# A change to a kernel

A Trainium2 kernel in Tile for eight cores. Each change is traced through the code before it is run; then its result is given, and at the end why.

## The inputs

From the reference program:

~~~python
kernel_name = 'mk_conv_preact_d1_conv_nchw64_f793cb'
~~~

The reference program's inputs, by name, type and shape, before any split over the cores:

~~~text
x: bfloat16 [8, 64, 224, 224]
L0_conv_W_id: bfloat16 [64, 64, 3, 3]
L0_conv_b_id: bfloat16 [64]
L0_conv_W_dl: bfloat16 [64, 64]
L0_conv_b_dl: bfloat16 [64]
L0_conv_W_al: bfloat16 [64, 64]
L0_conv_b_al: bfloat16 [64]
L0_conv_W1_low: bfloat16 [4, 64]
L0_conv_W2_low: bfloat16 [64, 4]
L0_conv_W_dh: bfloat16 [192, 192]
L0_conv_b_dh: bfloat16 [192]
L0_conv_W_ah: bfloat16 [192, 192]
L0_conv_b_ah: bfloat16 [192]
L0_conv_W1_high: bfloat16 [12, 192]
L0_conv_W2_high: bfloat16 [192, 12]
L0_conv_W_enc: bfloat16 [64, 256, 3, 3]
L0_conv_b_enc: bfloat16 [64]
~~~

## The kernel

This version passes the check below.

~~~python
import numpy as np
import ml_dtypes
import concourse.bass as bass
import concourse.tile as tile
from concourse import mybir
from concourse.libnrt import (
    PhysicalAddress,
    get_dma_mask_from_physical,
    logical_to_physical_core_id,
)
BF = mybir.dt.bfloat16
F32 = mybir.dt.float32
ALU = mybir.AluOpType
ACTF = mybir.ActivationFunctionType
AX = mybir.AxisListType
NC = 8
H = W = 224
C = 64
RS = H // NC
HALF = RS // 2
NK = HALF // 2
GN_N = 2 * H * W
EPS = 1e-5
DEC_LO = [-0.07576571478927333, -0.02963552764599851, 0.49761866763201545, 0.8037387518059161, 0.29785779560527736, -0.09921954357684722, -0.012603967262037833, 0.0322231006040427]
DEC_HI = [-0.0322231006040427, -0.012603967262037833, 0.09921954357684722, 0.29785779560527736, -0.8037387518059161, 0.49761866763201545, 0.02963552764599851, -0.07576571478927333]
MX = [0, 0, 6, 0, 0, 1, 1, 4, 5, 1, 3, 0, 0, 0, 3, 2]
MY = [0, 1, 0, 5, 2, 0, 2, 0, 0, 6, 0, 4, 6, 3, 5, 2]
def input_shard_spec():
    return {}
def _dilate(f, d):
    g = np.zeros((len(f) - 1) * d + 1)
    g[::d] = f
    return g
def _tables():
    base = np.convolve(_dilate(DEC_LO, 1), _dilate(DEC_LO, 2))
    gL = np.convolve(base, _dilate(DEC_LO, 4))
    gH = np.convolve(base, _dilate(DEC_HI, 4))
    n = H
    circ = {}
    for name, g in (("L", gL), ("H", gH)):
        m = np.zeros((n, n))
        for k, v in enumerate(g):
            m[np.arange(n), (np.arange(n) + k) % n] += v
        circ[name] = m
    def basis(u):
        b = np.cos(np.pi * u * (np.arange(n) + 0.5) / n) / np.sqrt(n)
        return b * np.sqrt(2.0) if u != 0 else b
    bs = np.stack([basis(u * 32) for u in range(7)], axis=1)
    proj = np.concatenate([circ["L"].T @ bs, circ["H"].T @ bs], axis=1)
    f = np.zeros((NC, 80, 2, 2, 74))
    for r in range(NC):
        for q in range(40):
            for par in range(2):
                rel = 2 * q + par if q < 39 else -2 + par
                for g in range(2):
                    dst = f[r, 40 * g + q, par, g]
                    for rho in range(30):
                        k = rel + 1 - rho
                        row = RS * r - 1 + rho
                        if 0 <= k < len(gL) and 0 <= row < H:
                            dst[2 * rho] = gL[k]
                            dst[2 * rho + 1] = gH[k]
                    if 0 <= rel < RS:
                        dst[60:74] = proj[RS * r + rel]
    ind = np.zeros((NC, 10, 4, W))
    for r in range(NC):
        for t, row in enumerate((RS * r, RS * r + 5, RS * r + 5, RS * r + RS - 1)):
            for dy in range(3):
                for dx in range(3):
                    for w in range(W):
                        ind[r, dy * 3 + dx, t, w] = 0 <= row + dy - 1 < H and 0 <= w + dx - 1 < W
            ind[r, 9, t, :] = 1
    hm = np.ones((NC, 128, 2))
    hm[0, :, 0] = 0
    hm[NC - 1, :, 1] = 0
    wf = np.zeros((112, 2, 462))
    for h in range(2):
        rows = slice(112 * h, 112 * h + 112)
        wf[:, h, 0:224] = circ["L"].T[rows]
        wf[:, h, 224:448] = circ["H"].T[rows]
        wf[:, h, 448:462] = proj[rows]
    psum = proj.sum(axis=0)
    d8 = (np.outer(psum, psum) / NC).reshape(2, 7, 2, 7).transpose(0, 2, 1, 3).reshape(196)
    dsum = np.array([bs[:, MX[g]].sum() * bs[:, MY[g]].sum() for g in range(16)])
    mask = np.zeros((49, 256))
    cf = np.zeros((128, 420))
    for o in range(256):
        g = o // 4 if o < 64 else (o - 64) // 12
        mask[MX[g] * 7 + MY[g], o] = 1
        if o < 64:
            cf[o, 384] = dsum[g]
        else:
            cf[(o - 64) % 96, 385 + (o - 64) // 96] = dsum[g]
    cf[:, 0:128] = np.kron(np.eye(64), np.ones((2, 2))) / GN_N
    for i in range(2):
        for c in range(64):
            for j in range(2):
                cf[i * 64 + c, 128 + 128 * i + j * 64 + c] = 1
    cf[:, 387] = 1.0
    gains = {"L": gL.sum(), "H": gH.sum()}
    for half, hh in enumerate("LH"):
        for kt, ww in enumerate("LH"):
            cf[64 * half : 64 * half + 64, 388 + kt] = -gains[hh] * gains[ww]
    for p in range(9):
        cf[p, 390 + p] = 1.0
    for p in range(128):
        cf[p, 400 + p % 2] = 1.0
        cf[p, 402 + p % 4] = 1.0
    cg = np.zeros((64, 452))
    cg[:, 0:196] = d8[None, :]
    cg[0:49, 196:452] = mask
    bf = ml_dtypes.bfloat16
    return dict(
        pf=f.reshape(NC, 80, 296).astype(bf),
        pi=ind.reshape(NC, 10, 896).astype(bf),
        hm=hm.astype(np.float32),
        wf=wf.reshape(112, 924).astype(bf),
        cf=cf.astype(np.float32),
        cg=cg.astype(np.float32),
        cb=np.eye(128).astype(bf),
    )
def kernel(tc, ins, outs):
    nc = tc.nc
    P = {k.replace("L0_conv_", ""): v for k, v in ins.items()}
    x = ins["x"]
    out = outs[0]
    T = _tables()
    dram = {k: nc.inline_tensor(v, name="tab_" + k) for k, v in T.items()}
    groups = [list(range(NC))]
    PE = nc.tensor
    V = nc.vector
    S = nc.scalar
    G = nc.gpsimd
    ET = mybir.EngineType
    from contextlib import ExitStack
    with ExitStack() as es:
        es.enter_context(tc.manual_schedule(engines={ET.PE, ET.Activation, ET.DVE, ET.SP}))
        cp = es.enter_context(tc.sbuf_pool(name="cp", bufs=1))
        pA = es.enter_context(tc.psum_pool(name="pA", bufs=2))
        pB = es.enter_context(tc.psum_pool(name="pB", bufs=2))
        pC = es.enter_context(tc.psum_pool(name="pC", bufs=2))
        pid = nc.sync.partition_id()
        X = [cp.tile([128, 30, W], BF, name=f"X{p}") for p in range(4)]
        S1 = cp.tile([112, 2, 74, 64], BF, name="S1")
        bands = cp.tile([128, 30, 2, W], BF, name="bands")
        E = cp.tile([128, NK, 448], BF, name="E")
        cfT = cp.tile([128, 420], F32, name="cfT")
        cgT = cp.tile([64, 452], F32, name="cgT")
        cbT = cp.tile([128, 128], BF, name="cbT")
        pfT = cp.tile([80, 296], BF, name="pfT")
        indT = cp.tile([128, 4, W], BF, name="indT")
        hmT = cp.tile([128, 2], F32, name="hmT")
        wfT = cp.tile([112, 924], BF, name="wfT")
        junk = cp.tile([128, 8, W], BF, name="junk")
        x0s = ExitStack()
        x0p = x0s.enter_context(tc.sbuf_pool(name="x0p", bufs=1))
        x0 = x0p.tile([80, 32, 2, W], BF, name="x0")
        WidN = x0p.tile([64, 576], BF, name="WidN")
        WencN = x0p.tile([64, 2304], BF, name="WencN")
        WalN = cp.tile([64, 64], BF, name="WalN")
        WahN = x0p.tile([96, 2, 192], BF, name="WahN")
        WdlN = cp.tile([64, 64], BF, name="WdlN")
        WdhN = x0p.tile([96, 2, 192], BF, name="WdhN")
        W1lN = cp.tile([4, 64], BF, name="W1lN")
        W1hN = cp.tile([12, 192], BF, name="W1hN")
        W2lN = cp.tile([64, 4], BF, name="W2lN")
        W2hN = cp.tile([96, 2, 12], BF, name="W2hN")
        bvec = cp.tile([128, 8], BF, name="bvec")
        Bt = cp.tile([128, 64], BF, name="Bt")
        wz = cp.tile([128, 512], BF, name="wz")
        V.memset(wz[:], 0.0)
        V.memset(Bt[:], 0.0)
        V.memset(bvec[:], 0.0)
        V.memset(indT[:], 0.0)
        ident = cbT
        S.dma_start(out=cbT[:], in_=dram["cb"][:, :])
        S.dma_start(out=WencN[:], in_=P["W_enc"][:, :, :, :].rearrange("o c a b -> o (c a b)"))
        S.dma_start(out=WidN[:], in_=P["W_id"][:, :, :, :].rearrange("o c a b -> o (c a b)"))
        S.dma_start(out=WdlN[:], in_=P["W_dl"][:, :])
        S.dma_start(out=WdhN[:], in_=P["W_dh"][:, :].rearrange("(k p) c -> p k c", k=2))
        WencR = x0p.tile([64, 9, 256], BF, name="WencR")
        WidR = x0p.tile([64, 9, 64], BF, name="WidR")
        G.tensor_copy(WencR[:], WencN[:].rearrange("p (c t) -> p t c", t=9))
        G.tensor_copy(WidR[:], WidN[:].rearrange("p (c t) -> p t c", t=9))
        xv = x[:, :, :, :].rearrange("b c (r q two) w -> b r q c two w", r=NC, two=2)
        xr = x[:, :, :, :].rearrange("b c (r h) w -> b c r h w", r=NC)
        nb1 = (pid + 1) % NC
        nb2 = (pid + 2) % NC
        nb7 = (pid + 7) % NC
        def load_rows(p, a, b):
            nc.sync.dma_start(
                out=X[p][:, 1 + a : 1 + b, :],
                in_=xr[2 * p : 2 * p + 2, :, bass.ds(pid, 1), a:b].rearrange("b c o h w -> (b c) (o h) w"),
            )
        def load_halo(p):
            nc.sync.dma_start(
                out=X[p][:, 0:1, :],
                in_=xr[2 * p : 2 * p + 2, :, bass.ds(nb7, 1), 27:28].rearrange("b c o h w -> (b c) (o h) w"),
            )
            nc.sync.dma_start(
                out=X[p][:, 29:30, :],
                in_=xr[2 * p : 2 * p + 2, :, bass.ds(nb1, 1), 0:1].rearrange("b c o h w -> (b c) (o h) w"),
            )
        def load_x0(blk, lo, n, q0, c0, c1, eng=nc.sync):
            for g in range(2):
                eng.dma_start(
                    out=x0[40 * g + lo : 40 * g + lo + n, c0:c1, :, :],
                    in_=xv[0, bass.ds(blk, 1), q0 : q0 + n, 32 * g + c0 : 32 * g + c1].rearrange("o q c t w -> (o q) c t w"),
                )
        load_rows(0, 0, 14)
        load_rows(0, 14, 28)
        nc.sync.dma_start(out=pfT[0:80, :], in_=dram["pf"][bass.ds(pid, 1), :, :].rearrange("o p e -> (o p) e"))
        load_x0(nb7, 39, 1, 13, 0, 32)
        for c0, c1 in ((0, 9), (9, 21), (21, 32)):
            load_x0(pid, 0, 14, 0, c0, c1)
            load_x0(nb1, 14, 14, 0, c0, c1)
            load_x0(nb2, 28, 11, 0, c0, c1)
            if c0 == 0:
                nc.sync.dma_start(out=cfT[:], in_=dram["cf"][:, :])
        nc.sync.dma_start(out=wfT[:], in_=dram["wf"][:, :])
        nc.sync.dma_start(out=cgT[:], in_=dram["cg"][:, :])
        nc.sync.dma_start(out=hmT[:], in_=dram["hm"][bass.ds(pid, 1), :, :].rearrange("o p e -> (o p) e"))
        load_halo(0)
        nc.sync.dma_start(out=WalN[:], in_=P["W_al"][:, :])
        nc.sync.dma_start(out=WahN[:], in_=P["W_ah"][:, :].rearrange("(k p) c -> p k c", k=2))
        nc.sync.dma_start(out=indT[0:10], in_=dram["pi"][bass.ds(pid, 1), :, :].rearrange("o p (a b) -> (o p) a b", a=4))
        def load_pair(p):
            load_rows(p, 0, 14)
            load_rows(p, 14, 28)
            load_halo(p)
        load_pair(1)
        G.dma_start(out=W1lN[:], in_=P["W1_low"][:, :])
        G.dma_start(out=W1hN[:], in_=P["W1_high"][:, :])
        G.dma_start(out=W2lN[:], in_=P["W2_low"][:, :])
        G.dma_start(out=W2hN[:], in_=P["W2_high"][:, :].rearrange("(k p) c -> p k c", k=2))
        col = lambda nm, a, b: P[nm][a:b].rearrange("(p one) -> p one", one=1)
        G.dma_start(out=bvec[0:64, 1:2], in_=col("b_dl", 0, 64))
        G.dma_start(out=bvec[0:96, 2:3], in_=col("b_dh", 0, 96))
        G.dma_start(out=bvec[0:96, 3:4], in_=col("b_dh", 96, 192))
        G.dma_start(out=bvec[0:64, 0:1], in_=col("b_id", 0, 64))
        G.dma_start(out=bvec[64:128, 0:1], in_=col("b_id", 0, 64))
        G.dma_start(out=bvec[0:64, 4:5], in_=col("b_al", 0, 64))
        G.dma_start(out=bvec[0:96, 5:6], in_=col("b_ah", 0, 96))
        G.dma_start(out=bvec[0:96, 6:7], in_=col("b_ah", 96, 192))
        G.dma_start(out=Bt[9:10, :], in_=P["b_enc"][:].rearrange("(one p) -> one p", one=1))
        Gm = cfT[:, 0:128]
        Rm = [cfT[:, 128:256], cfT[:, 256:384]]
        DCOL = cfT[0:96, 384:387]
        ONE = cfT[:, 387:388]
        NGAIN = cfT[:, 388:390]
        I9 = cfT[0:9, 390:399]
        SEL2 = cfT[:, 400:402]
        SEL4 = cfT[:, 402:406]
        D8 = cgT[:, 0:196]
        MASK = cgT[0:49, 196:452]
        def warm(n):
            for _ in range(n):
                ps = pA.tile([128, 512], F32, name="psWm", tag="a")
                PE.matmul(ps[:], wz[:, 0:128], wz[:], start=True, stop=True)
        W1T = cp.tile([96, 3, 12], BF, name="W1T")
        W2T = cp.tile([12, 3, 96], BF, name="W2T")
        WdT = cp.tile([64, 4, 192], BF, name="WdT")
        Wt = cp.tile([128, 9, 64], BF, name="Wt")
        WencT = x0p.tile([96, 3, 9, 64], BF, name="WencT")
        id2 = cp.tile([128, 64], BF, name="id2")
        bv = cp.tile([128, 8], F32, name="bv")
        bdD = cp.tile([96, 3], F32, name="bdD")
        V.memset(W1T[:], 0.0)
        V.memset(W2T[:], 0.0)
        V.memset(WencT[64:96, 0], 0.0)
        spl = ((0, 5), (5, 9))
        banks = [(pA, "a"), (pA, "a"), (pB, "b0"), (pB, "b1"), (pC, "c"), (pC, "c"), (pB, "b0"), (pB, "b1")]
        rot = [0]
        def bank(name):
            pool, tag = banks[rot[0] % 8]
            rot[0] += 1
            return pool.tile([128, 8, 64], F32, name=name, tag=tag)
        def id_transposes(s):
            t0, t1 = spl[s]
            ps = bank("psW")
            for t in range(t0, t1):
                for hh in range(2):
                    PE.matmul(ps[64 * hh : 64 * hh + 64, t - t0, :], WidR[:, t, :], ident[0:64, 0:64], start=True, stop=True)
            S.copy(Wt[:, t0:t1], ps[:, 0 : t1 - t0, :])
        def enc_transposes(blk, s):
            k0, kn = ((0, 64), (64, 96), (160, 96))[blk]
            t0, t1 = spl[s]
            ps = bank("psE")
            for t in range(t0, t1):
                PE.matmul(ps[0:kn, t - t0, :], WencR[:, t, k0 : k0 + kn], ident[0:64, 0:64], start=True, stop=True)
            S.copy(WencT[0:kn, blk, t0:t1], ps[0:kn, 0 : t1 - t0, :])
        def wd_transposes():
            ps = pA.tile([128, 512], F32, name="psM", tag="a")
            PE.matmul(ps[0:64, 0:64], WdlN[:], ident[0:64, 0:64], start=True, stop=True)
            for k in range(2):
                PE.matmul(ps[0:64, 192 + 96 * k : 288 + 96 * k], WdhN[:, k, 0::3], ident[0:96, 0:96], start=True, stop=True)
            V.tensor_copy(WdT[:, 0, 0:64], ps[0:64, 0:64])
            V.tensor_copy(WdT[:, 1, :], ps[0:64, 192:384])
            ps = pA.tile([128, 512], F32, name="psM", tag="a")
            for b in range(1, 3):
                for k in range(2):
                    PE.matmul(ps[0:64, 192 * (b - 1) + 96 * k : 192 * (b - 1) + 96 * k + 96], WdhN[:, k, b::3], ident[0:96, 0:96], start=True, stop=True)
            V.tensor_copy(WdT[:, 2:4, :], ps[0:64, 0:384].rearrange("p (a b) -> p a b", a=2))
        def mlp_transposes():
            ps = pA.tile([128, 512], F32, name="psM", tag="a")
            PE.matmul(ps[0:64, 0:4], W1lN[:], ident[0:4, 0:4], start=True, stop=True)
            for k in range(2):
                PE.matmul(ps[0:96, 12 + 12 * k : 24 + 12 * k], W1hN[:, 96 * k : 96 * k + 96], ident[0:12, 0:12], start=True, stop=True)
            PE.matmul(ps[0:4, 64:128], W2lN[:], ident[0:64, 0:64], start=True, stop=True)
            for k in range(2):
                PE.matmul(ps[0:12, 128 + 96 * k : 224 + 96 * k], W2hN[:, k, :], ident[0:96, 0:96], start=True, stop=True)
            V.tensor_copy(W1T[0:64, 0, 0:4], ps[0:64, 0:4])
            V.tensor_copy(W1T[:, 1:3, :], ps[0:96, 12:36].rearrange("p (a b) -> p a b", a=2))
            V.tensor_copy(W2T[0:4, 0, 0:64], ps[0:4, 64:128])
            V.tensor_copy(W2T[:, 1:3, :], ps[0:12, 128:320].rearrange("p (a b) -> p a b", a=2))
        st = cp.tile([128, 4, 2], F32, name="st")
        sa = cp.tile([128, 4, 2], F32, name="sa")
        bn = cp.tile([128, 4, 14, 6], F32, name="bn")
        mv = cp.tile([128, 4, 3], F32, name="mv")
        def stat_v(p, q):
            V.bn_stats(bn[:, p, q], X[p][:, 1 + 2 * q : 3 + 2 * q, :].rearrange("p a b -> p (a b)"))
        def stat_a(p, na):
            src = X[p][:, 29 - na : 29, :]
            S.activation(junk[:, 0:na], src, ACTF.Square, accum_out=sa[:, p, 1:2])
            S.activation(junk[:, 0:na], src, ACTF.Identity, accum_out=sa[:, p, 0:1])
        def stat_end(p, na):
            nd = RS - na
            V.bn_aggr(mv[:, p, 0:2], bn[:, p, 0 : nd // 2])
            V.scalar_tensor_tensor(mv[:, p, 2:3], mv[:, p, 0:1], mv[:, p, 0:1], mv[:, p, 1:2], ALU.mult, ALU.add)
            if na:
                V.scalar_tensor_tensor(st[:, p, 0:1], mv[:, p, 0:1], float(nd * W), sa[:, p, 0:1], ALU.mult, ALU.add)
                V.scalar_tensor_tensor(st[:, p, 1:2], mv[:, p, 2:3], float(nd * W), sa[:, p, 1:2], ALU.mult, ALU.add)
            else:
                V.tensor_scalar(st[:, p, :], mv[:, p, 0:3:2], float(nd * W), None, ALU.mult)
        def allgather(dst, src):
            with tc.collective(replica_groups=groups, sems=1, shared_outs=[dst]) as cc:
                inc = cc.remote_dma_broadcast_einops(dst, src, remote_sem=cc.sems[0], repeat="R v e -> S (R v) e")
                cc.wait_inc(cc.sems[0], inc, acquire=[dst])
        def exchange(p0, n):
            nv = 2 * n
            ps = pC.tile([128, 512], F32, name="psX", tag="c")
            PE.matmul(ps[0:nv, 0:128], st[:, p0 : p0 + n, :].rearrange("p a b -> p (a b)"), Gm, start=True, stop=True)
            mine = cp.tile([nv, 128], F32, name=f"mine{p0}")
            V.tensor_copy(mine[:], ps[0:nv, 0:128])
            every = cp.tile([8 * nv, 128], F32, name=f"every{p0}")
            allgather(every[:], mine[:])
            return every
        mean = cp.tile([128, 5], F32, name="mean")
        rstd = cp.tile([128, 5], F32, name="rstd")
        sdv = cp.tile([128, 5], F32, name="sdv")
        shift = cp.tile([128, 5], F32, name="shift")
        cbias = cp.tile([128, 2, 4], F32, name="cbias")
        Wc = cp.tile([128, 4, 64], BF, name="Wc")
        edge = cp.tile([128, 4, 4], F32, name="edge")
        dummy = cp.tile([1, 1], F32, name="dummy")
        oneb = cp.tile([128, 1], BF, name="oneb")
        def affine(ps, cols, n, after=None):
            src = ps[:, 0 : 2 * n].rearrange("p (a b) -> p a b", b=2)
            sc = cp.tile([128, 2, n], F32, name=f"sc{cols.start}")
            dm = mean[:, cols]
            V.tensor_copy(dm, src[:, :, 0])
            V.tensor_tensor(sc[:, 0], dm, dm, ALU.mult)
            V.tensor_tensor(sc[:, 1], src[:, :, 1], sc[:, 0], ALU.subtract)
            V.tensor_scalar(sc[:, 1], sc[:, 1], 0.0, EPS, ALU.max, ALU.add)
            S.activation(sdv[:, cols], sc[:, 1], ACTF.Sqrt)
            if after:
                after()
            V.reciprocal(rstd[:, cols], sdv[:, cols])
            V.scalar_tensor_tensor(shift[:, cols], dm, -1.0, rstd[:, cols], ALU.mult, ALU.mult)
        def fold(p0, n):
            sl = slice(p0, p0 + n)
            ps2 = pC.tile([128, 512], F32, name="psR2", tag="c")
            for i in range(2):
                PE.matmul(ps2[:, 4 * i : 4 * i + n], Rm[i], mean[:, sl], start=True, stop=True)
            V.tensor_scalar(cbias[:, :, sl], ps2[:, 0:8].rearrange("p (a b) -> p a b", a=2)[:, :, 0:n], bv[:, 0:1], None, ALU.add)
            for p in range(p0, p0 + n):
                V.scalar_tensor_tensor(Wc[:, p, :], id2[:], sdv[:, p : p + 1], Wt[:, 4, :], ALU.mult, ALU.add)
        def norm_halo(p):
            for e in range(2):
                V.tensor_tensor(edge[:, p, 2 * e : 2 * e + 1], rstd[:, p : p + 1], hmT[:, e : e + 1], ALU.mult)
                V.tensor_tensor(edge[:, p, 2 * e + 1 : 2 * e + 2], shift[:, p : p + 1], hmT[:, e : e + 1], ALU.mult)
                row = 29 * e
                V.tensor_scalar(X[p][:, row, :], X[p][:, row, :], edge[:, p, 2 * e : 2 * e + 1], edge[:, p, 2 * e + 1 : 2 * e + 2], ALU.mult, ALU.add)
        def norm(p, a, b):
            V.tensor_scalar(X[p][:, a:b, :], X[p][:, a:b, :], rstd[:, p : p + 1], shift[:, p : p + 1], ALU.mult, ALU.add)
        fv = pfT[:].rearrange("p (a b) -> p a b", a=2)
        S1e = [S1[:, h].rearrange("p k (g c) -> p c g k", g=2) for h in range(2)]
        ev = [0]
        def step1(c0, n):
            for h in range(2):
                ps = pB.tile([128, 512], F32, name="ps1", tag=f"b{ev[0] % 2}")
                for ci in range(n):
                    for par in range(2):
                        PE.matmul(
                            ps[0:112, 148 * ci : 148 * ci + 148],
                            x0[:, c0 + ci, par, 112 * h : 112 * h + 112],
                            fv[:, par, :],
                            start=par == 0,
                            stop=par == 1,
                        )
                eng = S.copy if ev[0] % 2 else V.tensor_copy
                eng(S1e[h][:, c0 : c0 + n], ps[0:112, 0 : 148 * n].rearrange("p (c g k) -> p c g k", g=2, k=74))
                ev[0] += 1
        bsh = cp.tile([128, 2, 3], F32, name="bsh")
        scl = cp.tile([128, 3], F32, name="scl")
        def step2(rho, both=False):
            ps = pC.tile([128, 512], F32, name="ps2", tag="c")
            for h in range(2):
                PE.matmul(ps[:, 0:448], S1[:, h, 2 * rho : 2 * rho + 2, :].rearrange("p a b -> p (a b)"), wfT[:, 462 * h : 462 * h + 448], start=h == 0, stop=h == 1)
            e = 1 if rho == 0 else 2 if rho == 29 else 0
            for kt in range(2):
                src = ps[:, 224 * kt : 224 * kt + 224]
                if both and kt:
                    V.tensor_scalar(bands[:, rho, kt, :], src, scl[:, e : e + 1], bsh[:, kt, e : e + 1], ALU.mult, ALU.add)
                else:
                    S.activation(bands[:, rho, kt, :], src, ACTF.Identity, bias=bsh[:, kt, e : e + 1], scale=scl[:, e : e + 1])
        rng = {0: (slice(1, 224), slice(0, 223)), 1: (slice(0, 224), slice(0, 224)), 2: (slice(0, 223), slice(1, 224))}
        taps = [4, 1, 7, 0, 3, 6, 2, 5, 8]
        Weff = cp.tile([128, 2, 9, 64], BF, name="Weff")
        lk = cp.tile([128, 448], F32, name="lk")
        def enc(k):
            ps = pA.tile([128, 2, W], F32, name="psEn", tag="a")
            for n, (kt, t) in enumerate([(kt, t) for kt in range(2) for t in taps]):
                dy, dx = divmod(t, 3)
                oc, ic = rng[dx]
                for j in range(2):
                    r0 = 14 * j + 2 * k + dy
                    PE.matmul(ps[64 * j : 64 * j + 64, :, oc], Weff[:, kt, t, :], bands[:, r0 : r0 + 2, kt, ic], start=n == 0, stop=False)
            for j in range(2):
                t0 = 0 if (j == 0 and k == 0) else 2 if (j == 1 and k == NK - 1) else 1
                PE.matmul(ps[64 * j : 64 * j + 64], Bt[:], indT[:, t0 : t0 + 2, :], start=False, stop=True)
            pf = ps[:].rearrange("p a b -> p (a b)")
            S.activation(lk[:], pf, ACTF.Copy, scale=0.01)
            V.tensor_tensor(E[:, k, :], pf, lk[:], ALU.max)
        def conv(k, p, pt=None, n0=0, n1=9):
            if pt is None:
                pt = [pB.tile([128, 512], F32, name=f"pt{i}", tag=f"b{i}") for i in range(2)]
            for n, t in list(enumerate(taps))[n0:n1]:
                dy, dx = divmod(t, 3)
                oc, ic = rng[dx]
                for j in range(2):
                    for i in range(2):
                        r0 = 14 * j + 2 * k + dy
                        hs = slice(64 * i, 64 * i + 64)
                        w = Wc[hs, p, :] if t == 4 else Wt[hs, t, :]
                        PE.matmul(
                            pt[i][64 * j : 64 * j + 64, 0:448].rearrange("p (a b) -> p a b", a=2)[:, :, oc],
                            w,
                            X[p][hs, r0 : r0 + 2, ic],
                            start=n == 0,
                            stop=n == 8,
                        )
            return pt
        def evict(k, p, pt, stage, pp):
            for i in range(2):
                V.scalar_tensor_tensor(stage[:, pp, i, :], pt[i][:, 0:448], cbias[:, i, p : p + 1], E[:, k, :], ALU.add, ALU.add)
        S.activation(dummy[:], wz[0:1, 0:1], ACTF.Sqrt)
        warm(13)
        for blk in range(3):
            for sp in range(2):
                enc_transposes(blk, sp)
            warm(1)
        id_transposes(0)
        warm(1)
        id_transposes(1)
        NA = 8
        for q in range(5):
            stat_v(0, q)
        V.tensor_copy(id2[0:64, :], ident[0:64, 0:64])
        V.tensor_copy(id2[64:128, :], ident[64:128, 64:128])
        for q in range(5, 10):
            stat_v(0, q)
        stat_a(0, NA)
        stat_end(0, NA)
        warm(8)
        step1(0, 3)
        warm(1)
        step1(3, 3)
        ev0 = exchange(0, 1)
        warm(1)
        step1(6, 3)
        wd_transposes()
        mlp_transposes()
        warm(1)
        for c0 in (9, 12, 15):
            step1(c0, 3)
            warm(1)
        V.tensor_copy(oneb[:], ONE)
        V.tensor_copy(bv[:], bvec[:])
        V.tensor_tensor(bdD[:], bv[0:96, 1:4], DCOL, ALU.mult)
        psd = pC.tile([128, 512], F32, name="psd", tag="c")
        PE.matmul(psd[:, 0:2], ev0[:], SEL2[0:16, :], start=True, stop=True)
        PE.matmul(psd[0:64, 2:4], ev0[:, 0:64], SEL2[0:16, :], start=True, stop=True)
        PE.matmul(psd[64:128, 2:4], ev0[:, 0:64], SEL2[0:16, :], start=True, stop=True)
        src = psd[:, 0:4].rearrange("p (a b) -> p a b", b=2)
        sc = cp.tile([128, 2, 2], F32, name="sc0")
        c5 = slice(0, 5, 4)
        step1(18, 3)
        V.tensor_copy(mean[:, c5], src[:, :, 0])
        V.tensor_tensor(sc[:, 0], mean[:, c5], mean[:, c5], ALU.mult)
        V.tensor_tensor(sc[:, 1], src[:, :, 1], sc[:, 0], ALU.subtract)
        V.tensor_scalar(sc[:, 1], sc[:, 1], 0.0, EPS, ALU.max, ALU.add)
        S.activation(sdv[:, c5], sc[:, 1], ACTF.Sqrt)
        warm(1)
        step1(21, 3)
        warm(1)
        m0, a0 = mean[:, 4:5], rstd[:, 4:5]
        V.reciprocal(rstd[:, c5], sdv[:, c5])
        WdS = cp.tile([64, 4, 192], BF, name="WdS")
        nm0 = cp.tile([64, 1], F32, name="nm0")
        V.tensor_scalar(nm0[:], mean[0:64, 4:5], -1.0, None, ALU.mult)
        V.tensor_copy(scl[:, 0:1], a0)
        step1(24, 3)
        V.tensor_scalar(WdS[:, 0, 0:64], WdT[:, 0, 0:64], rstd[0:64, 4:5], None, ALU.mult)
        V.tensor_scalar(WdS[:, 1:4, :], WdT[:, 1:4, :], rstd[0:64, 4:5], None, ALU.mult)
        warm(1)
        step1(27, 3)
        for e in range(2):
            V.tensor_tensor(scl[:, 1 + e : 2 + e], a0, hmT[:, e : e + 1], ALU.mult)
        step1(30, 2)
        for kt in range(2):
            V.tensor_scalar(bsh[:, kt, :], scl[:], m0, NGAIN[:, kt : kt + 1], ALU.mult, ALU.mult)
        S.activation(dummy[:], wz[0:1, 0:1], ACTF.Sigmoid)
        V.scalar_tensor_tensor(shift[:, 0:1], mean[:, 0:1], -1.0, rstd[:, 0:1], ALU.mult, ALU.mult)
        norm_halo(0)
        psz = pC.tile([128, 512], F32, name="psz", tag="c")
        psz4 = psz[0:64, 0:196].rearrange("p (h a u v) -> p h a u v", h=2, a=2, u=7)
        for hu in range(2):
            for u in range(7):
                for h in range(2):
                    PE.matmul(
                        psz4[:, hu, :, u, :],
                        S1[:, h, 60 + 7 * hu + u, :],
                        wfT[:, 462 * h + 448 : 462 * h + 462],
                        start=h == 0,
                        stop=h == 1,
                    )
        zg = cp.tile([64, 4, 49], BF, name="zg")
        V.scalar_tensor_tensor(zg[:].rearrange("p a b -> p (a b)"), D8, nm0[:], psz[0:64, 0:196], ALU.mult, ALU.add)
        step2(0)
        psp = pA.tile([128, 512], F32, name="psp", tag="a")
        PE.matmul(psp[0:49, 0:64], zg[:, 0, :], WdS[:, 0, 0:64], start=True, stop=True)
        for b in range(3):
            PE.matmul(psp[0:49, 64:256], zg[:, 1 + b, :], WdS[:, 1 + b, :], start=b == 0, stop=b == 2)
        pm = x0p.tile([49, 256], BF, name="pm")
        V.tensor_tensor(pm[:], psp[0:49, 0:256], MASK, ALU.mult)
        step2(1)
        psy = pA.tile([128, 512], F32, name="psy", tag="a")
        PE.matmul(psy[0:1, 0:256], oneb[0:49, :], pm[:], start=True, stop=True)
        ymine = x0p.tile([1, 256], BF, name="ymine")
        V.tensor_copy(ymine[:], psy[0:1, 0:256])
        yall = cp.tile([8, 256], BF, name="yall")
        allgather(yall[:], ymine[:])
        for rho in (2, 3, 14):
            step2(rho, True)
        step2(15)
        fold(0, 1)
        warm(1)
        psq = pA.tile([128, 512], F32, name="psq", tag="a")
        for k, o0 in enumerate((0, 64, 160)):
            PE.matmul(psq[0:96, k : k + 1], yall[:, o0 : o0 + 96], oneb[0:8, :], start=True, stop=True)
        yv = cp.tile([96, 3], BF, name="yv")
        V.tensor_tensor(yv[:], psq[0:96, 0:3], bdD[:], ALU.add)
        V.memset(X[2][0:1, 1, 0:2], 0.0)
        V.memset(X[2][0:1, 15, 0:2], 0.0)
        load_pair(2)
        load_pair(3)
        warm(1)
        psh = pA.tile([128, 512], F32, name="psh", tag="a")
        PE.matmul(psh[0:12, 0:1], W1T[:, 0, :], yv[:, 0:1], start=True, stop=True)
        for k in range(2):
            PE.matmul(psh[0:12, 1:2], W1T[:, 1 + k, :], yv[:, 1 + k : 2 + k], start=k == 0, stop=k == 1)
        hid = cp.tile([12, 2], BF, name="hid")
        V.tensor_scalar(hid[:], psh[0:12, 0:2], 0.0, None, ALU.max)
        warm(1)
        pss = pA.tile([128, 512], F32, name="pss", tag="a")
        PE.matmul(pss[0:96, 0:1], W2T[:, 0, :], hid[:, 0:1], start=True, stop=True)
        for k in range(2):
            PE.matmul(pss[0:96, 1 + k : 2 + k], W2T[:, 1 + k, :], hid[:, 1:2], start=True, stop=True)
        sg = cp.tile([96, 3], F32, name="sg")
        S.activation(sg[:], pss[0:96, 0:3], ACTF.Sigmoid)
        norm(0, 1, 4)
        norm(0, 14, 18)
        sWl = x0p.tile([64, 64], BF, name="sWl")
        sWh = x0p.tile([96, 2, 192], BF, name="sWh")
        sba = x0p.tile([96, 3, 9], BF, name="sba")
        V.tensor_scalar(sWl[:], WalN[:], sg[0:64, 0:1], None, ALU.mult)
        for k in range(2):
            V.tensor_scalar(sWh[:, k], WahN[:, k], sg[:, 1 + k : 2 + k], None, ALU.mult)
        step2(16, True)
        step2(17, True)
        for blk in range(3):
            S.activation(sba[:, blk], bv[0:96, 4 + blk : 5 + blk].to_broadcast([96, 9]), ACTF.Copy, scale=sg[:, blk : blk + 1])
        for kt in range(2):
            for s, (t0, t1) in enumerate(spl):
                ps = (pC if kt else pA).tile([128, 8, 64], F32, name="psF", tag="c" if kt else "a")
                if kt == 0:
                    PE.matmul(ps[0:64, 0 : t1 - t0, :], sWl[:], WencT[0:64, 0, t0:t1, :], start=True, stop=True)
                    hb = ((64, 1),)
                else:
                    hb = ((0, 0), (64, 2))
                for p0, b in hb:
                    for k in range(2):
                        PE.matmul(ps[p0 : p0 + 64, 0 : t1 - t0, :], sWh[:, k, b::3], WencT[:, 1 + k, t0:t1, :], start=k == 0, stop=k == 1)
                (S.copy if s else V.tensor_copy)(Weff[:, kt, t0:t1], ps[:, 0 : t1 - t0, :])
        b9 = x0p.tile([9, 9, 64], F32, name="b9")
        for t0, t1 in spl:
            ps9 = pB.tile([128, 8, 64], F32, name="ps9", tag="b0" if t0 else "b1")
            for blk in range(3):
                PE.matmul(ps9[0:9, 0 : t1 - t0, :], sba[:, blk, :], WencT[:, blk, t0:t1, :], start=blk == 0, stop=blk == 2)
            V.tensor_tensor(b9[:, t0:t1], ps9[0:9, 0 : t1 - t0, :], I9[:, t0:t1].rearrange("p (a one) -> p a one", one=1).to_broadcast([9, t1 - t0, 64]), ALU.mult)
        with nc.allow_low_precision("bias row"):
            V.tensor_reduce(Bt[0:9, :], b9[:].rearrange("p t o -> p o t"), AX.X, ALU.add)
        pools = {}
        ov = out[:, :, :, :].rearrange("b o (r j k) w -> r j o b (k w)", r=NC, j=2)
        nship = [0]
        def ship(k, b0, n, stage):
            nb = 2 * n
            land = pools["lnd"].tile([128, 7, 4, 448], BF, name="land")
            inc = sum(
                get_dma_mask_from_physical(logical_to_physical_core_id(r, 0), logical_to_physical_core_id(0, 0)).bit_count()
                for r in range(1, NC)
            )
            with tc.collective(
                replica_groups=groups, sems=1, shared_outs=[land[:]], alternate_barrier_sems=True, stream=f"ship{nship[0] % 2}"
            ) as cc:
                nship[0] += 1
                for arm in tc.SwitchCoreId([ET.Pool, ET.SP], n=128):
                    lg = arm.logical
                    r = lg % NC
                    if r == 0:
                        cc.wait_entry_barrier(synchronizes=[land[:]])
                        cc.wait_inc(cc.sems[0], inc, acquire=[land[:]])
                        for rr in range(NC):
                            for j in range(2):
                                src = (
                                    stage[64 * j : 64 * j + 64, 0:n].rearrange("p a b e -> p (a b) e")
                                    if rr == 0
                                    else land[64 * j : 64 * j + 64, rr - 1, 0:nb]
                                )
                                nc.sync.dma_start(
                                    out=ov[rr, j, :, b0 : b0 + nb, 448 * k : 448 * k + 448],
                                    in_=src,
                                )
                    else:
                        tgt = PhysicalAddress.from_phys(logical_to_physical_core_id(lg - r, arm.node_id_4), node_id=arm.node_id_4)
                        mask = get_dma_mask_from_physical(arm.pa.phys, tgt.phys)
                        cc.remote_dma(
                            land[:, r - 1, 0:nb].rearrange("p a e -> p (a e)"),
                            stage[:, 0:n].rearrange("p a b e -> p (a b e)"),
                            remote_sem=cc.sems[0],
                            pid=tgt.pnc,
                            routing_id=tgt.rid,
                            dma_engine_mask=mask,
                        )
        def new_stage():
            return pools["stg"].tile([128, 2, 2, 448], BF, name="stage")
        norm(0, 4, 14)
        norm(0, 18, 29)
        x0s.close()
        pools["stg"] = es.enter_context(tc.sbuf_pool(name="stg", bufs=3))
        pools["lnd"] = es.enter_context(tc.sbuf_pool(name="lnd", bufs=2))
        for q in range(3):
            stat_v(1, q)
        enc(0)
        pt = conv(0, 0)
        stage = new_stage()
        evict(0, 0, pt, stage, 0)
        ship(0, 0, 1, stage)
        S.activation(dummy[:], wz[0:1, 0:1], ACTF.Sqrt)
        for q in range(3, 10):
            stat_v(1, q)
        stat_a(1, NA)
        stat_end(1, NA)
        for rho in (4, 5, 18, 19):
            step2(rho)
        ev1 = exchange(1, 1)
        enc(1)
        psr = pC.tile([128, 512], F32, name="psr", tag="c")
        PE.matmul(psr[:, 0:2], ev1[:], SEL2[0:16, :], start=True, stop=True)
        affine(psr, slice(1, 2), 1)
        fold(1, 1)
        norm_halo(1)
        norm(1, 1, 29)
        pt = conv(0, 1)
        stage = new_stage()
        evict(0, 1, pt, stage, 0)
        ship(0, 2, 1, stage)
        state = dict(enc=1, step2=1)
        def chunk(k, hh, mid=None):
            stage = new_stage()
            for pp in range(2):
                pt = conv(k, 2 * hh + pp)
                evict(k, 2 * hh + pp, pt, stage, pp)
                if pp == 0 and mid:
                    mid()
            ship(k, 4 * hh, 2, stage)
        def nxt(k):
            for rho in (2 * k + 2, 2 * k + 3, 2 * k + 16, 2 * k + 17):
                if rho < 14 or rho > 17:
                    step2(rho)
            enc(k)
        def stats23(p):
            for q in range(10):
                stat_v(p, q)
            stat_a(p, NA)
            stat_end(p, NA)
        chunk(1, 0, lambda: nxt(2))
        stats23(2)
        chunk(2, 0, lambda: nxt(3))
        stats23(3)
        ev2 = exchange(2, 2)
        chunk(3, 0)
        psr = pC.tile([128, 512], F32, name="psr", tag="c")
        PE.matmul(psr[:, 0:4], ev2[:], SEL4[0:32, :], start=True, stop=True)
        affine(psr, slice(2, 4), 2)
        fold(2, 2)
        for p in (2, 3):
            norm_halo(p)
            norm(p, 1, 29)
        chunk(0, 1, lambda: nxt(4))
        chunk(1, 1)
        chunk(4, 0, lambda: nxt(5))
        chunk(2, 1)
        chunk(5, 0, lambda: nxt(6))
        chunk(3, 1)
        chunk(6, 0)
        chunk(4, 1)
        chunk(5, 1)
        chunk(6, 1)
~~~

## The check

Each version is built for the chip and then run in the instruction-level simulator with its race detector on. The run must end, and the outputs must be finite and agree with the reference within bounds. A version can fail by a data race, a semaphore race, a deadlock, NaN or inf, wrong values, a read of memory that it has not written, or a refusal by the build. The simulator fills memory that was never written with NaN and refuses most reads of bytes that still belong to an earlier tile. Tile gives a tile its slot at its first write; tiles of one tag take their slots in the order in which the code first writes them, while other ready work may be reordered; a deadlock over slots is found when the kernel is built.

## Change 1, to the kernel above

~~~diff
--- before.py
+++ after.py
@@ -180,8 +180,6 @@
         S.dma_start(out=WdhN[:], in_=P["W_dh"][:, :].rearrange("(k p) c -> p k c", k=2))
         WencR = x0p.tile([64, 9, 256], BF, name="WencR")
         WidR = x0p.tile([64, 9, 64], BF, name="WidR")
-        G.tensor_copy(WencR[:], WencN[:].rearrange("p (c t) -> p t c", t=9))
-        G.tensor_copy(WidR[:], WidN[:].rearrange("p (c t) -> p t c", t=9))
         xv = x[:, :, :, :].rearrange("b c (r q two) w -> b r q c two w", r=NC, two=2)
         xr = x[:, :, :, :].rearrange("b c (r h) w -> b c r h w", r=NC)
         nb1 = (pid + 1) % NC
@@ -269,6 +267,8 @@
         V.memset(W2T[:], 0.0)
         V.memset(WencT[64:96, 0], 0.0)
         spl = ((0, 5), (5, 9))
+        V.tensor_copy(WencR[:], WencN[:].rearrange("p (c t) -> p t c", t=9))
+        S.copy(WidR[:], WidN[:].rearrange("p (c t) -> p t c", t=9))
         banks = [(pA, "a"), (pA, "a"), (pB, "b0"), (pB, "b1"), (pC, "c"), (pC, "c"), (pB, "b0"), (pB, "b1")]
         rot = [0]
         def bank(name):
@@ -294,13 +294,13 @@
             PE.matmul(ps[0:64, 0:64], WdlN[:], ident[0:64, 0:64], start=True, stop=True)
             for k in range(2):
                 PE.matmul(ps[0:64, 192 + 96 * k : 288 + 96 * k], WdhN[:, k, 0::3], ident[0:96, 0:96], start=True, stop=True)
-            V.tensor_copy(WdT[:, 0, 0:64], ps[0:64, 0:64])
-            V.tensor_copy(WdT[:, 1, :], ps[0:64, 192:384])
+            S.copy(WdT[:, 0, 0:64], ps[0:64, 0:64])
+            S.copy(WdT[:, 1, :], ps[0:64, 192:384])
             ps = pA.tile([128, 512], F32, name="psM", tag="a")
             for b in range(1, 3):
                 for k in range(2):
                     PE.matmul(ps[0:64, 192 * (b - 1) + 96 * k : 192 * (b - 1) + 96 * k + 96], WdhN[:, k, b::3], ident[0:96, 0:96], start=True, stop=True)
-            V.tensor_copy(WdT[:, 2:4, :], ps[0:64, 0:384].rearrange("p (a b) -> p a b", a=2))
+            S.copy(WdT[:, 2:4, :], ps[0:64, 0:384].rearrange("p (a b) -> p a b", a=2))
         def mlp_transposes():
             ps = pA.tile([128, 512], F32, name="psM", tag="a")
             PE.matmul(ps[0:64, 0:4], W1lN[:], ident[0:4, 0:4], start=True, stop=True)
@@ -309,10 +309,8 @@
             PE.matmul(ps[0:4, 64:128], W2lN[:], ident[0:64, 0:64], start=True, stop=True)
             for k in range(2):
                 PE.matmul(ps[0:12, 128 + 96 * k : 224 + 96 * k], W2hN[:, k, :], ident[0:96, 0:96], start=True, stop=True)
-            V.tensor_copy(W1T[0:64, 0, 0:4], ps[0:64, 0:4])
-            V.tensor_copy(W1T[:, 1:3, :], ps[0:96, 12:36].rearrange("p (a b) -> p a b", a=2))
-            V.tensor_copy(W2T[0:4, 0, 0:64], ps[0:4, 64:128])
-            V.tensor_copy(W2T[:, 1:3, :], ps[0:12, 128:320].rearrange("p (a b) -> p a b", a=2))
+            mlp_ps.append(ps)
+        mlp_ps = []
         st = cp.tile([128, 4, 2], F32, name="st")
         sa = cp.tile([128, 4, 2], F32, name="sa")
         bn = cp.tile([128, 4, 14, 6], F32, name="bn")
@@ -404,7 +402,8 @@
         bsh = cp.tile([128, 2, 3], F32, name="bsh")
         scl = cp.tile([128, 3], F32, name="scl")
         def step2(rho, both=False):
-            ps = pC.tile([128, 512], F32, name="ps2", tag="c")
+            pool, tag = (pC, "c") if not both or rho % 2 else (pB, f"b{rho // 2 % 2}")
+            ps = pool.tile([128, 512], F32, name="ps2", tag=tag)
             for h in range(2):
                 PE.matmul(ps[:, 0:448], S1[:, h, 2 * rho : 2 * rho + 2, :].rearrange("p a b -> p (a b)"), wfT[:, 462 * h : 462 * h + 448], start=h == 0, stop=h == 1)
             e = 1 if rho == 0 else 2 if rho == 29 else 0
@@ -461,33 +460,33 @@
                 enc_transposes(blk, sp)
             warm(1)
         id_transposes(0)
+        id_transposes(1)
         warm(1)
-        id_transposes(1)
-        NA = 8
-        for q in range(5):
-            stat_v(0, q)
-        V.tensor_copy(id2[0:64, :], ident[0:64, 0:64])
-        V.tensor_copy(id2[64:128, :], ident[64:128, 64:128])
-        for q in range(5, 10):
+        wd_transposes()
+        warm(2)
+        mlp_transposes()
+        warm(2)
+        NA = 6
+        for q in range(11):
             stat_v(0, q)
         stat_a(0, NA)
         stat_end(0, NA)
-        warm(8)
+        V.tensor_copy(W1T[0:64, 0, 0:4], mlp_ps[0][0:64, 0:4])
+        V.tensor_copy(W1T[:, 1:3, :], mlp_ps[0][0:96, 12:36].rearrange("p (a b) -> p a b", a=2))
+        V.tensor_copy(W2T[0:4, 0, 0:64], mlp_ps[0][0:4, 64:128])
+        V.tensor_copy(W2T[:, 1:3, :], mlp_ps[0][0:12, 128:320].rearrange("p (a b) -> p a b", a=2))
         step1(0, 3)
         warm(1)
         step1(3, 3)
         ev0 = exchange(0, 1)
         warm(1)
-        step1(6, 3)
-        wd_transposes()
-        mlp_transposes()
-        warm(1)
-        for c0 in (9, 12, 15):
-            step1(c0, 3)
-            warm(1)
+        V.tensor_copy(id2[0:64, :], ident[0:64, 0:64])
+        V.tensor_copy(id2[64:128, :], ident[64:128, 64:128])
         V.tensor_copy(oneb[:], ONE)
         V.tensor_copy(bv[:], bvec[:])
         V.tensor_tensor(bdD[:], bv[0:96, 1:4], DCOL, ALU.mult)
+        for c0 in (6, 9, 12, 15, 18):
+            step1(c0, 3)
         psd = pC.tile([128, 512], F32, name="psd", tag="c")
         PE.matmul(psd[:, 0:2], ev0[:], SEL2[0:16, :], start=True, stop=True)
         PE.matmul(psd[0:64, 2:4], ev0[:, 0:64], SEL2[0:16, :], start=True, stop=True)
@@ -495,15 +494,12 @@
         src = psd[:, 0:4].rearrange("p (a b) -> p a b", b=2)
         sc = cp.tile([128, 2, 2], F32, name="sc0")
         c5 = slice(0, 5, 4)
-        step1(18, 3)
         V.tensor_copy(mean[:, c5], src[:, :, 0])
         V.tensor_tensor(sc[:, 0], mean[:, c5], mean[:, c5], ALU.mult)
         V.tensor_tensor(sc[:, 1], src[:, :, 1], sc[:, 0], ALU.subtract)
         V.tensor_scalar(sc[:, 1], sc[:, 1], 0.0, EPS, ALU.max, ALU.add)
         S.activation(sdv[:, c5], sc[:, 1], ACTF.Sqrt)
-        warm(1)
         step1(21, 3)
-        warm(1)
         m0, a0 = mean[:, 4:5], rstd[:, 4:5]
         V.reciprocal(rstd[:, c5], sdv[:, c5])
         WdS = cp.tile([64, 4, 192], BF, name="WdS")
@@ -513,7 +509,6 @@
         step1(24, 3)
         V.tensor_scalar(WdS[:, 0, 0:64], WdT[:, 0, 0:64], rstd[0:64, 4:5], None, ALU.mult)
         V.tensor_scalar(WdS[:, 1:4, :], WdT[:, 1:4, :], rstd[0:64, 4:5], None, ALU.mult)
-        warm(1)
         step1(27, 3)
         for e in range(2):
             V.tensor_tensor(scl[:, 1 + e : 2 + e], a0, hmT[:, e : e + 1], ALU.mult)
~~~

### Trace

1. Hunks in order.
   - Hunk 1 removes the two `G.tensor_copy` writes of `WencR` and `WidR`.
   - Hunk 2 writes them again after the `WencT` memset, `WencR` on V and `WidR` on S.
   - Hunk 3 moves the three `WdT` evictions from V to S (pool `pA`, tag "a").
   - Hunk 4 drops the `W1T`/`W2T` evictions from `mlp_transposes` and keeps the PSUM tile in `mlp_ps`.
   - Hunk 5 sends `step2(rho, True)` with even rho to `pB`, tag b0 or b1.
   - Hunk 6 reorders the opening: `wd_transposes` and `mlp_transposes` move early, `NA` goes from 8 to 6, `stat_v(0, q)` runs for q in range(11), the evictions come from `mlp_ps[0]`, and the `id2`, `oneb`, `bv`, `bdD` writes and several `step1` and `warm` calls move.
   - Hunks 7 and 8 delete `step1(18, 3)` at its old place and some warms.

2. `WencR` and `WidR`: does anything read them before the new writes? The readers are `enc_transposes` and `id_transposes`, called after `warm(13)`, later in the code than both copies. The sources `WencN` and `WidN` are filled by `S.dma_start` earlier. `WencN` is [64, 2304] = 256 x 9, and its view "p t c" is [64, 9, 256], equal to `WencR`. `WidN` is [64, 576] = 64 x 9 and matches [64, 9, 64]. Both copies are SBUF to SBUF in bf16, legal on V and S. Tile supplies the DMA wait and the wait of PE on the new writer. Closed.

3. `WdT` on S: the source is PSUM in fp32, which ScalarE may read, and the output is bf16 in SBUF. The columns match: `WdT[:, 2:4, :]` is 2 x 192 = 384 columns against `ps[0:64, 0:384]`. Columns 64:192 of `WdT[:, 0]` stay unwritten as before; readers use `WdT[:, 0, 0:64]` and `WdT[:, 1:4, :]`. Closed.

4. Deferred `mlp_ps`: can the held bank block its own release? Tag "a" has two slots. After `mlp_transposes()` comes `warm(2)`, so one slot can stay with `psM` until V evicts it. The copies follow 11 `stat_v`, then `stat_end(0, NA)`, which needs `sa` from S. S reaches `stat_a` after the enc, id and wd copies, whose matmuls all precede the mlp ones on PE. `X[0]` comes by SP DMA. None of these waits for a PE instruction after the second warm. If that warm must wait for `psM`, V still reaches the four copies and frees it. No cycle.

5. Are `W1T` and `W2T` still right? Their memsets are on V, earlier than the four copies. The matmul columns are 0:4, 12:36, 64:128 and 128:320, and the copies read exactly those on the same partitions. The readers `psh` and `pss` come much later. The bank is one tile, with PE finished before V starts under Tile's tracking. Closed.

6. `step2` pools: the calls with `both` are rho 2, 3, 14, 16, 17. Rho 2 gives 2//2%2 = 1, b1; rho 3 goes to `pC`; rho 14 gives 7%2 = 1, b1; rho 16 gives 8%2 = 0, b0; rho 17 goes to `pC`. Tile [128, 512] F32 is one bank. The pools still total 2 + 4 + 2 = 8 banks. The evictions follow within the call, and `ps9` on b0/b1 comes after them. No hold-up appears.

7. `step1` coverage: 0, 3, then 6, 9, 12, 15, 18, then 21, 24, 27, and 30 with n = 2 cover 0..31 once. `ev` advances by two per call, so h = 0 stays on b0 with V and h = 1 on b1 with S. `psd` now follows `step1(18, 3)` on PE, and V reads `psd` next; nothing before it needs `psd`. `id2` is first read in `fold(0, 1)`, and `bv` by `bdD` directly after its copy. These moves hold.

8. `NA` = 6 for p = 0: `stat_v` takes rows 1+2q : 3+2q, so q = 0 gives 1..2, q = 5 gives 11..12, q = 10 gives 21..22. `stat_a` takes `X[p][:, 29 - na : 29, :]`, rows 23..28. Together they cover 1..28 once. `stat_end` has nd = 22 and reads `bn[:, 0, 0:11]`, all written. Pair 0 is consistent.

9. `NA` is also read later: does the code for p = 1, 2, 3 follow it? The unchanged lines are `for q in range(3): stat_v(1, q)` and `for q in range(3, 10): stat_v(1, q)`, so q = 0..9, rows 1..20. Then `stat_a(1, NA)` takes rows 23..28. Rows 21 and 22 are counted by neither.

10. `stat_end(1, NA)` executes `V.bn_aggr(mv[:, p, 0:2], bn[:, p, 0 : nd // 2])` with nd = 28 - 6 = 22, hence `bn[:, 1, 0:11]`. Slot `bn[:, 1, 10]` has no writer: the only writer of `bn` is `stat_v`, no call has p = 1 and q = 10, and no memset of `bn` exists. `bn` lies in `cp`, bufs=1, allocated once under its own name, and `cp` is open from the start, so no earlier tile left finite bytes there. The simulator's fill makes those six fp32 words NaN.

11. Does the NaN survive? `bn_aggr` combines 11 records into `mv[:, 1, 0:2]`. The mean goes into `st[:, 1, 0:1]` by mult and add, then through the `Gm` matmul into `ev1` and `affine`, where `V.tensor_copy(dm, src[:, :, 0])` puts it in `mean`. The `ALU.max` with 0.0 acts only on the variance column; `shift` still takes `dm`, so `norm(1, 1, 29)` spoils `X[1]`. `stats23` repeats the flaw with `range(10)` for p = 2 and 3. Had the fill been finite, two missing rows would still skew the statistics.

12. Weighing: no deadlock, race or illegal operand was found in the moved instructions. The certain fault, on every schedule, is `bn_aggr` over eleven records where ten were written. Its cause is an unwritten read (G). The setup fills never-written bytes with NaN and reserves refusal for bytes of an earlier tile, so it should show as NaN on the way, starting at `mv[:, 1]`. The forecast is E, with G as the near alternative.

Verdict before the run: it produces NaN or inf (chance of passing: 2 in 100).

### Result

The version read memory that it had not written, or went out of bounds.

~~~text
concourse.bass_interp.WorkerFailure: Worker process crashed during simulation: 1 (exit code 1), 2 (exit code 1), 3 (exit code 1), 4 (exit code 1), 5 (exit code 1), 6 (exit code 1), 7 (exit code 1), 8 (exit code 1)
Worker 1 raised RuntimeError: Attempt to read data for sbuf tensor bn_217 (id: 47) accessed memory that's partially uninitialized
(The other workers' errors are in this exception's `raised`, and on stderr.)
~~~

## Trying a fix

Step 10 found it: the message's `bn_217` is the tile `bn`, read in part unwritten by `bn_aggr` over `bn[:, 1, 0:11]`. Both remaining loops need q = 10, in `range(3, 10)` and in `stats23`; this supplies rows 21 and 22 and keeps `NA = 6`.

~~~diff
--- before.py
+++ after.py
@@ -664,5 +664,5 @@
         ship(0, 0, 1, stage)
         S.activation(dummy[:], wz[0:1, 0:1], ACTF.Sqrt)
-        for q in range(3, 10):
+        for q in range(3, 11):
             stat_v(1, q)
         stat_a(1, NA)
@@ -697,5 +697,5 @@
             enc(k)
         def stats23(p):
-            for q in range(10):
+            for q in range(11):
                 stat_v(p, q)
             stat_a(p, NA)
~~~

Each pair then writes records 0..10, exactly what `bn[:, p, 0 : nd // 2]` reads, and rows 1..22 plus 23..28 cover all 28 rows once. `bn` has 14 record slots, so no space is added. The added reads of `X[p]` precede its normalisation. What remains is a fault later in the run, in the shipping, that the early stop hid; the trace found none there. Chance of passing: 93 in 100.

The patched version passed the check.

The pass bears out the cause: with record 10 written for pairs 1 to 3, the refusal is gone and nothing behind it fails. The patch cures the fault, as rows 21 and 22 are now counted. It gives up nothing of the change. The literals 11 still do not follow `NA`, so another value would need them recounted. The simulator alone ran the patched version, not a chip, and neither hunk was tested by itself.

## Why change 1 failed

The rule comes from the check and the message: a read like this one, by `bn_aggr` on V, of unwritten bytes of an SBUF tile is refused at the read. Before the change, `NA = 8` gave 20 // 2 = 10 records, so the literals agreed.

A chip's result would be wrong too (not run): by the code, rows 21 and 22 drop out, and whatever bytes lie in record 10 enter the mean and variance.

The trace in hindsight. The cause was found, but the forecast of how it shows was wrong. Steps 9 and 10 decided it.

Step 12 is false in "reserves refusal for bytes of an earlier tile, so it should show as NaN on the way". The check lists "a read of memory that it has not written" as a failure of its own, and the simulator stopped at a read of `bn`. The spread through `mean` and `norm(1, 1, 29)` in step 11 was therefore never reached.

The recounted figures hold: eleven records read, ten written, six words each. The patched version's pass supports steps 2 to 8 in the simulator only.

To carry over. When a change alters a constant that splits work between two engines, recompute every loop bound and slice that depends on it, literals included, for each tile rather than only the first. A VectorE read of an SBUF record with no writer is refused by this checker at the read itself, before any NaN can spread.
